# A change to a kernel

A Trainium2 kernel in raw Bass. Each change is traced through the code before it is run; then its result is given, and at the end why.

## The inputs

The reference program's inputs, by name, type and shape:

~~~text
x: float32 [32, 256, 256]
ctx_1024: float32 [32, 256, 256]
L0_xattn_wq: float32 [256, 256]
L0_xattn_bq: float32 [256]
L0_xattn_wk: float32 [256, 256]
L0_xattn_bk: float32 [256]
L0_xattn_wv: float32 [256, 256]
L0_xattn_bv: float32 [256]
L0_xattn_wo: float32 [256, 256]
L0_xattn_bo: float32 [256]
L0_ffn_Wg: float32 [8, 256]
L0_ffn_W1: float32 [8, 512, 256]
L0_ffn_b1: float32 [8, 512]
L0_ffn_A1: float32 [8, 16, 256]
L0_ffn_B1: float32 [8, 512, 16]
L0_ffn_W2: float32 [8, 256, 512]
L0_ffn_b2: float32 [8, 256]
L0_ffn_A2: float32 [8, 16, 512]
L0_ffn_B2: float32 [8, 256, 16]
L0_ffn_W3: float32 [8, 512, 256]
L0_ffn_b3: float32 [8, 512]
L0_ffn_A3: float32 [8, 16, 256]
L0_ffn_B3: float32 [8, 512, 16]
~~~

## The kernel

This version passes the check below. Parts that the changes do not touch are left out, as marked.

~~~python
from contextlib import ExitStack
import concourse.bass as bass
from concourse import mybir
F32 = mybir.dt.float32
BF16 = mybir.dt.bfloat16
U32 = mybir.dt.uint32
I32 = mybir.dt.int32
ALU = mybir.AluOpType
ACT = mybir.ActivationFunctionType
AX_X = mybir.AxisListType.X
P = 128
D = 256
KC = D // P
HEADS = 16
# ... lines 15 to 21 left out
TOK = 512
# ... lines 23 to 25 left out
ROW = D + 4
# ... lines 27 to 34 left out
def halves_matmul(pe, out, lhs, rhs, first, last):
    lhs_hi, lhs_lo = lhs
    rhs_hi, rhs_lo = rhs
    pe.matmul(out, lhs_hi, rhs_hi, start=first, stop=False)
    pe.matmul(out, lhs_lo, rhs_hi, start=False, stop=False)
    return pe.matmul(out, lhs_hi, rhs_lo, start=False, stop=last)
def split_projections(nc, dram, wq_sb):
    with ExitStack() as ctx:
        proj_in = ctx.enter_context(nc.sbuf_tensor("proj_in", [P, 4, KC * D], F32))
        proj_loaded = [ctx.enter_context(nc.semaphore(f"proj_loaded{n}")) for n in range(4)]
        proj_hi = ctx.enter_context(nc.semaphore("proj_hi"))
        proj_lo = ctx.enter_context(nc.semaphore("proj_lo"))
        block = ctx.enter_context(nc.Block())
        part = lambda n: slice(n * KC * D, (n + 1) * KC * D)
        @block.sync
        def _(sp):
            for n in range(4):
                sp.dma_start(proj_in[:, n, :], dram["w_qkvo"][:, part(n)]).then_inc(proj_loaded[n], 16)
            sp.wait_ge(proj_lo, 4)
        @block.scalar
        def _(act):
            for n in range(4):
                act.wait_ge(proj_loaded[n], 16)
                act.copy(wq_sb["hi"][:, part(n)], proj_in[:, n, :]).then_inc(proj_hi, 1)
        @block.vector
        def _(dve):
            for n in range(4):
                dve.wait_ge(proj_hi, n + 1)
                dve.tensor_tensor(wq_sb["lo"][:, part(n)], proj_in[:, n, :], wq_sb["hi"][:, part(n)],
                                  ALU.subtract).then_inc(proj_lo, 1)
def attention(nc, t, dram, wq_sb, NB):
    with ExitStack() as ctx:
        sb = lambda n, s, d: ctx.enter_context(nc.sbuf_tensor(n, s, d))
        pb = lambda n, s, d: ctx.enter_context(nc.psum_tensor(n, s, d))
        sem = lambda n: ctx.enter_context(nc.semaphore(n))
        x_in = [sb(f"x_in{k}", [P, TT, D], F32) for k in range(2)]
        x_res = [sb(f"x_res{k}", [P, TT, D], F32) for k in range(2)]
        xn = sb("xn", [P, TT, D], F32)
        stats = sb("stats", [P, TT, 6], F32)
        mean_var = sb("mean_var", [P, TT, 2], F32)
        rstd = sb("rstd", [P, TT], F32)
        xt_hi = sb("xt_hi", [P, KC, TOK], BF16)
        xt_lo = sb("xt_lo", [P, KC, TOK], BF16)
        ctx_in = [sb(f"ctx_in{k}", [P, KC, TOK], F32) for k in range(2)]
        ct_hi = sb("ct_hi", [P, KC, TOK], BF16)
        ct_lo = sb("ct_lo", [P, KC, TOK], BF16)
        qk = sb("qk", [P, KC, 4, TOK], BF16)
        stack = [sb(f"stack{k}", [P, HEADS, 2, TOK], BF16) for k in range(2)]
        vals = [sb(f"vals{k}", [P, TT, HEADS, 32], F32) for k in range(2)]
        expo = sb("expo", [P, E_RING, 2, D], F32)
        maxes = sb("maxes", [P, TT, HEADS], F32)
        negmax = sb("negmax", [HEADS, 2, TOK], BF16)
        sums_t = [sb(f"sums_t{k}", [P, 2, D], F32) for k in range(2)]
        inverse = sb("inverse", [P, 2, 16], F32)
        heads_n = sb("heads_n", [P, TT, HEADS, DH], F32)
        ht_hi = sb("ht_hi", [P, KC, TOK], BF16)
        ht_lo = sb("ht_lo", [P, KC, TOK], BF16)
        bias_o = sb("bias_o", [P, D], F32)
        power = sb("power", [P, TT], F32)
        hold = sb("hold", [P, 1], F32)
        var_eps = sb("var_eps", [P, TT], F32)
        x1 = [sb(f"x1_{k}", [P, TT, D], F32) for k in range(2)]
        bias_qk = sb("bias_qk", [P, 2, KC], F32)
        bias_v = sb("bias_v", [P, D], F32)
        ident = sb("ident", [P, P], F32)
        ones = sb("ones", [P, P], F32)
        st_bank = [pb(f"st_bank{k}", [P, 2, D], F32) for k in range(2)]
        s_bank = [pb(f"s_bank{k}", [P, 2, D], F32) for k in range(2)]
# ... lines 103 to 109 stand in the diff
        res_loaded = [sem(f"res_loaded{k}") for k in range(2)]
        ln_step = sem("ln_step")
        xn_ready = sem("xn_ready")
        ct_hi_ready = sem("ct_hi_ready")
        ct_lo_ready = sem("ct_lo_ready")
        bank_ready = sem("bank_ready")
        bank_free = sem("bank_free")
        hi_ready = sem("hi_ready")
        unstacked = sem("unstacked")
        stacked = sem("stacked")
        st_ready = sem("st_ready")
        exp_done = sem("exp_done")
# ... lines 122 to 128 stand in the diff
        rstd_ready = sem("rstd_ready")
        res_ready = sem("res_ready")
        ht_hi_ready = sem("ht_hi_ready")
        negmax_ready = sem("negmax_ready")
        negmax_stacked = sem("negmax_stacked")
        x1_stored = [sem(f"x1_stored{k}") for k in range(2)]
        FIRST, EACH = 17, 17
        IN_0, MAX_0, IN_1 = 0, 8, 9
        def fills(q):
            if isinstance(q, int) and q == NB - 2:
                s = FIRST + EACH * q
                return dict(start=s, sums=[s, s + 1, s + 2, s + 3], max=s + 4, turn=s + 5, out=s + 7)
            if isinstance(q, int) and q == NB - 1:
                s = FIRST + EACH * (q - 1) + 9
                return dict(start=s, sums=[s, s + 1, s + 2, s + 3], turn=s + 4, out=s + 6)
            s = FIRST + EACH * q
            return dict(start=s, sums=[s, s + 1, s + 2, s + 3], proj=s + 4, max=s + 10, turn=s + 11,
                        v=s + 13, out=s + 15)
# ... lines 147 to 168 stand in the diff
            def stack_inputs(p, k, proj):
                sp.wait_ge(bank_free, proj + 6 + 2)
                for c in range(KC):
                    sp.dma_start(dram["qk"][k, c], qk[:, c]).then_inc(unstacked, 16)
                sp.wait_ge(unstacked, 16 * KC * (p + 1))
                for u in range(4):
                    for side, half in ((0, u // 2), (1, u % 2)):
                        sp.dma_start(stack[k][DH * u:DH * u + DH, :, side, :],
                                     dram["qk_by_row"][k, 2 * side + half]).then_inc(stacked, 16)
            def stack_max(k, fill):
                sp.wait_ge(bank_free, fill + 1 + 2)
                for n in range(2):
                    sp.dma_start(stack[k][MAX_ROW + n:MAX_ROW + n + 1, :, 0, :], negmax[:, n, :])\
                        .then_inc(negmax_stacked, 16)
            for k in range(2):
# ... lines 184 to 202 stand in the diff
                    stack_inputs(q + 2, k, f["proj"])
                sp.wait_ge(bank_free, f["out"] + 2 + 2)
                sp.dma_start(dram["x1"][q], x1[k][:]).then_inc(x1_stored[k], 16)
            def last():
                for k in range(2):
                    sp.wait_ge(x1_stored[k], 16 * (NB // 2 + 1))
            steady(sp, first, step, last)
        @block.gpsimd
        def _(pool):
            pool.memset(ones[:], 1.0).then_inc(ident_ready, 1)
            pool.wait_ge(ident_ready, 1)
            pool.affine_select(out=ident[:], in_=ones[:], compare_op=ALU.is_equal, fill=0.0, base=0,
# ... lines 215 to 221 stand in the diff
            def split_ctx(p, k):
# ... lines 223 to 231 stand in the diff
                                   ALU.add).then_inc(res_ready, 1)
                if not is_last(q, 2):
                    deviations(q + 2)
                    split_ctx(q + 2, k)
# ... lines 236 to 242 stand in the diff
                return bank[b % 2]
            def weights(n, c, cols):
                at = (n * KC + c) * D
                return tuple(wq_sb[h][:, at + cols.start:at + cols.stop] for h in ("hi", "lo"))
            def project_qk(p, f, b, between=lambda g: None):
                pe.wait_ge(xn_ready, p + 1)
                for c in range(KC):
                    between(c)
                    out = fill(f + c, b + c)
                    for a in range(TT):
                        ins = pe.transpose(out[:, a * P:(a + 1) * P], xn[:, a, c * P:(c + 1) * P], ident[:])
                    ins.then_inc(bank_ready, 1)
                for n in range(2):
                    between(2 + 2 * n)
                    if n == 0:
                        pe.wait_ge(bank_free, f + 4)
                        src = (xt_hi, xt_lo)
                    else:
                        pe.wait_ge(ct_lo_ready, p + 1)
                        src = (ct_hi, ct_lo)
                    for m in range(KC):
                        g = 2 + 2 * n + m
                        if m:
                            between(g)
                        out = fill(f + g, b + g)
                        for c in range(KC):
                            ins = halves_matmul(pe, out[:], weights(n, c, slice(m * P, m * P + P)),
                                                (src[0][:, c, :], src[1][:, c, :]), c == 0, c == KC - 1)
                        ins.then_inc(bank_ready, 1)
            def project_v(f, b):
                for g in range(2):
                    out = fill(f + g, b + g)
                    for half in range(2):
                        a = 2 * g + half
                        tok = slice(a * P, a * P + P)
                        for c in range(KC):
                            ins = halves_matmul(pe, out[:, half * D:(half + 1) * D],
                                                (ct_hi[:, c, tok], ct_lo[:, c, tok]),
                                                weights(2, c, slice(0, D)), c == 0, c == KC - 1)
                    ins.then_inc(bank_ready, 1)
            def row_scores(p, k, u):
                if u == 0:
                    pe.wait_ge(stacked, (p + 1) * 16 * STACK_DMAS)
                pe.wait_ge(max_done, p * SLOTS + u + 1)
                a, h0 = u // 8, 2 * (u % 8)
                keys = slice((a // 2) * D, (a // 2) * D + D)
                for n in range(2):
                    ins = pe.matmul(s_bank[u % 2][:, n, :],
                                    stack[k][0:MAX_ROW, h0 + n, 0, a * P:(a + 1) * P],
                                    stack[k][0:MAX_ROW, h0 + n, 1, keys], start=True, stop=True)
                ins.then_inc(s_ready, 1)
            def turn_maxima(p, f, b):
                out = fill(f, b)
                pe.wait_ge(max_done, (p + 1) * SLOTS + 2)
                for a in range(TT):
                    ins = pe.transpose(out[0:HEADS, a * P:(a + 1) * P], maxes[:, a, :], ident[:])
                ins.then_inc(bank_ready, 1)
            def slot(u):
                return u // 16, (u // 4) % 4, (u // 2) % 2, u % 2
            def col_scores(q, k, u):
                if u == 0:
                    pe.wait_ge(negmax_stacked, (q + 1) * 32)
                pe.wait_ge(exp_done, q * SLOTS + u + 1)
                j, i, c, hh = slot(u)
                keys = slice(j * D + c * P, j * D + c * P + P)
                for n in range(2):
                    h = 4 * i + 2 * hh + n
                    ins = pe.matmul(st_bank[u % 2][:, n, :], stack[k][0:STACK_ROWS, h, 1, keys],
                                    stack[k][0:STACK_ROWS, h, 0, j * D:(j + 1) * D], start=True, stop=True)
                ins.then_inc(st_ready, 1)
            def values(q, k, v):
                u = 2 * v
                j, i, c, _ = slot(u)
                pe.wait_ge(exp_done, q * SLOTS + u + 4)
                g2 = 2 * j + i // 2
                if v == 0:
                    pe.wait_ge(bank_free, fills(q)["start"])
                if i % 2 == 0 and c == 0:
                    pe.wait_ge(sums_ready, 4 * q + g2 + 1)
                for g in range(4):
                    s = (u + g // 2) % E_RING
                    ins = pe.matmul(pv_bank[g2 % 2][32 * g:32 * g + 32, i % 2, :],
                                    vals[k][:, 2 * j + c, 4 * i + g, :], expo[:, s, g % 2, :],
                                    start=(c == 0), stop=(c == 1), tile_position=(0, 32 * g))
                ins.then_inc(pv_done, 1)
            def turn_sums(q, k, n):
                out = fill(fills(q)["sums"][n], bank_of(q, k, "sums", n))
                pe.wait_ge(sums_ready, 4 * q + n + 1 + 2)
                for half in range(2):
                    for i in range(2):
                        at = (2 * half + i) * P
                        ins = pe.transpose(out[:, at:at + P], sums_t[n % 2][:, i, half * P:(half + 1) * P],
                                           ident[:])
                ins.then_inc(bank_ready, 1)
            def turn_heads(q, k):
                f, b = fills(q)["turn"], bank_of(q, k, "turn")
                pe.wait_ge(bank_free, fills(q)["sums"][3] + 1 + 2)
                for c in range(KC):
                    out = fill(f + c, b + c)
                    for a in range(TT):
                        ins = pe.transpose(out[:, a * P:(a + 1) * P],
                                           heads_n[:, a, c * 8:(c + 1) * 8, :].rearrange("p h d -> p (h d)"),
                                           ident[:])
                    ins.then_inc(bank_ready, 1)
            def output(q, k):
                f, b = fills(q)["out"], bank_of(q, k, "out")
                pe.wait_ge(bank_free, fills(q)["turn"] + 2 + 2)
                for g in range(2):
                    out = fill(f + g, b + g)
                    for half in range(2):
                        tok = slice((2 * g + half) * P, (2 * g + half + 1) * P)
                        for c in range(KC):
                            ins = halves_matmul(pe, out[:, half * D:(half + 1) * D],
                                                (ht_hi[:, c, tok], ht_lo[:, c, tok]),
                                                weights(3, c, slice(0, D)), c == 0, c == KC - 1)
                    ins.then_inc(bank_ready, 1)
# ... lines 359 to 368 stand in the diff
                for u in range(SLOTS):
                    col_scores(q, k, u)
                    if u >= LAG and not is_last(q, 1):
                        row_scores(q + 1, 1 - k, u - LAG)
                    if u % 2 == 1 and u > 1:
                        values(q, k, u // 2 - 1)
                    if u % 8 == 6 and u > 8:
                        turn_sums(q, k, u // 8 - 1)
                values(q, k, SLOTS // 2 - 1)
                def trailing(n):
                    if n == 1:
                        turn_sums(q, k, 3)
                    if not is_last(q, 1):
                        row_scores(q + 1, 1 - k, SLOTS - LAG + n)
                trailing(0)
                trailing(1)
                if not is_last(q, 2):
                    project_qk(q + 2, f["proj"], bank_of(q, k, "proj"), lambda g: trailing(2 + g))
                else:
                    for n in range(2, LAG):
                        trailing(n)
                if not is_last(q, 1):
                    turn_maxima(q + 1, f["max"], bank_of(q, k, "max"))
                turn_heads(q, k)
                if not is_last(q, 2):
                    project_v(f["v"], bank_of(q, k, "v"))
                output(q, k)
            steady(pe, first, step, lambda: None)
        @block.scalar
        def _(act):
            act.sem_inc(exp_done, 2)
            act.sem_inc(sums_ready, 2)
            act.wait_ge(loaded, 48)
            def inputs(p, f, b):
                for c in range(KC):
                    act.wait_ge(bank_ready, f + c + 1)
                    act.copy(xt_hi[:, c, :], bank[(b + c) % 2][:]).then_inc(hi_ready, 1)
                for n in range(2):
                    for m in range(KC):
                        g = 2 + 2 * n + m
                        if g == 2 and not (isinstance(p, int) and p == 0):
                            act.wait_ge(unstacked, p * 16 * KC)
                        act.wait_ge(bank_ready, f + g + 1)
                        act.activation(qk[:, m, 2 * n, :], bank[(b + g) % 2][:], ACT.Identity,
                                       bias=bias_qk[:, n, m:m + 1]).then_inc(hi_ready, 1)
            def maxima(p, f, b):
                act.wait_ge(bank_ready, f + 1)
                if not (isinstance(p, int) and p == 0):
                    act.wait_ge(negmax_stacked, p * 32)
                act.mul(negmax[:, 0, :], bank[b % 2][0:HEADS, :], -1.0).then_inc(negmax_ready, 1)
            def exponentials(q, k, u):
                act.wait_ge(st_ready, q * SLOTS + u + 1)
                act.wait_ge(pv_done, q * (SLOTS // 2) + u // 2 + 1)
                act.activation(expo[:, u % E_RING, :, :], st_bank[u % 2][:], ACT.Exp,
                               scale=SCALE).then_inc(exp_done, 1)
            def copy_sums(q, n):
                act.wait_ge(pv_done, q * (SLOTS // 2) + 4 * (n + 1) + E_RING // 2)
                act.wait_ge(bank_ready, fills(q)["sums"][n - 2] + 1 if n > 1 else fills(q)["start"])
                act.copy(sums_t[n % 2][:], pv_bank[n % 2][:]).then_inc(sums_ready, 1)
            def heads_hi(q, k):
                f, b = fills(q)["turn"], bank_of(q, k, "turn")
                for c in range(KC):
                    act.wait_ge(bank_ready, f + c + 1)
                    act.copy(ht_hi[:, c, :], bank[(b + c) % 2][:]).then_inc(ht_hi_ready, 1)
            def first():
                inputs(0, IN_0, IN_0)
                maxima(0, MAX_0, MAX_0)
                inputs(1, IN_1, IN_1)
            def step(q, k):
                f = fills(q)
                for u in range(SLOTS):
                    exponentials(q, k, u)
                    if u % 8 == 3 and u > 8:
                        copy_sums(q, u // 8 - 1)
                copy_sums(q, 3)
                if not is_last(q, 2):
                    inputs(q + 2, f["proj"], bank_of(q, k, "proj"))
                if not is_last(q, 1):
                    maxima(q + 1, f["max"], bank_of(q, k, "max"))
                heads_hi(q, k)
            steady(act, first, step, lambda: None)
        @block.vector
        def _(dve):
# ... lines 452 to 466 stand in the diff
                    ins = dve.bn_stats(stats[:, a, :], x_in[k][:, a, :])
                ins.then_inc(ln_step, 1)
                dve.wait_ge(ln_step, 2 * p + 1)
                dve.memset(hold[:], 0.0)
                for a in range(TT):
                    ins = dve.bn_aggr(mean_var[:, a, :], stats[:, a, :])
                ins.then_inc(ln_step, 1)
                dve.wait_ge(ln_step, 2 * p + 2)
                dve.tensor_scalar(var_eps[:], mean_var[:, :, 1], EPS, None, ALU.add).then_inc(var_ready, 1)
                dve.wait_ge(rstd_ready, p + 1)
                if reads is not None:
                    dve.wait_ge(bank_ready, reads)
                for a in range(TT):
                    ins = dve.tensor_scalar(xn[:, a, :], x_in[k][:, a, :], mean_var[:, a, 0:1],
                                            rstd[:, a:a + 1], ALU.subtract, ALU.mult)
                ins.then_inc(xn_ready, 1)
            def split_ctx(p, k, reads):
                dve.wait_ge(ctx_loaded[k], (p - k) * 8 + 16)
                if reads is not None:
                    dve.wait_ge(bank_ready, reads)
                    dve.wait_ge(ct_lo_ready, p)
                dve.tensor_copy(ct_hi[:], ctx_in[k][:]).then_inc(ct_hi_ready, 1)
            def split_qk(p, f, b, between=lambda g: None):
                for c in range(KC):
                    between(c)
                    dve.wait_ge(hi_ready, 6 * p + c + 1)
                    dve.tensor_tensor(xt_lo[:, c, :], bank[(b + c) % 2][:], xt_hi[:, c, :],
                                      ALU.subtract).then_inc(bank_free, 1)
                for n in range(2):
                    for m in range(KC):
                        g = 2 + 2 * n + m
                        between(g)
                        dve.wait_ge(hi_ready, 6 * p + g + 1)
                        dve.scalar_tensor_tensor(out=qk[:, m, 2 * n + 1, :], in0=bank[(b + g) % 2][:],
                                                 scalar=bias_qk[:, n, m:m + 1], in1=qk[:, m, 2 * n, :],
                                                 op0=ALU.add, op1=ALU.subtract).then_inc(bank_free, 1)
            def keep_v(k, f, b):
                for g in range(2):
                    dve.wait_ge(bank_ready, f + 1 + g)
                    for half in range(2):
                        ins = dve.tensor_tensor(
                            vals[k][:, 2 * g + half, :, 0:DH],
                            bank[(b + g) % 2][:, half * D:(half + 1) * D].rearrange("p (h d) -> p h d", d=DH),
                            bias_v[:].rearrange("p (h d) -> p h d", d=DH), ALU.add)
                    ins.then_inc(bank_free, 1)
            def row_max(p, u, reads=None):
                dve.wait_ge(s_ready, p * SLOTS + u + 1)
                if u == 0 and reads is not None:
                    dve.wait_ge(bank_ready, reads)
                a, h0 = u // 8, 2 * (u % 8)
                dve.tensor_reduce(maxes[:, a, h0:h0 + 2], s_bank[u % 2][:], AX_X, ALU.max)\
                    .then_inc(max_done, 1)
            def maxima(p, f, b):
                dve.wait_ge(negmax_ready, p + 1)
                dve.scalar_tensor_tensor(out=negmax[:, 1, :], in0=bank[b % 2][0:HEADS, :], scalar=-1.0,
                                         in1=negmax[:, 0, :], op0=ALU.mult, op1=ALU.subtract)\
                    .then_inc(bank_free, 1)
            def divide(q, k, n):
                f, b = fills(q)["sums"][n], bank_of(q, k, "sums", n)
                dve.wait_ge(bank_ready, f + 1)
                dve.reciprocal(inverse[:, n % 2], bank[b][:, DH::32]).then_inc(inverse_ready, 1)
                dve.wait_ge(inverse_ready, 4 * q + n + 1)
                j, h = n // 2, 8 * (n % 2)
                dve.tensor_tensor(heads_n[:, 2 * j:2 * j + 2, h:h + 8, :],
                                  bank[b][:].rearrange("p (a h d) -> p a h d", a=2, d=32)[:, :, :, 0:DH],
                                  inverse[:, n % 2].rearrange("p (a h) -> p a h", a=2).unsqueeze(3)
                                  .to_broadcast([P, 2, 8, DH]), ALU.mult).then_inc(bank_free, 1)
            def heads_lo(q, k):
                b = bank_of(q, k, "turn")
                for c in range(KC):
                    dve.wait_ge(ht_hi_ready, KC * q + c + 1)
                    dve.tensor_tensor(ht_lo[:, c, :], bank[(b + c) % 2][:], ht_hi[:, c, :],
                                      ALU.subtract).then_inc(bank_free, 1)
            def output(q, k):
                f, b = fills(q)["out"], bank_of(q, k, "out")
                dve.wait_ge(res_ready, q + 1)
                dve.wait_ge(x1_stored[k], (q - k) * 8 + 16)
                for g in range(2):
                    dve.wait_ge(bank_ready, f + g + 1)
                    dve.tensor_tensor(x1[k][:, 2 * g:2 * g + 2, :],
                                      bank[(b + g) % 2][:].rearrange("p (a d) -> p a d", d=D),
                                      x_res[k][:, 2 * g:2 * g + 2, :], ALU.add).then_inc(bank_free, 1)
# ... lines 549 to 556 stand in the diff
                    row_max(0, u)
                maxima(0, MAX_0, MAX_0)
                split_qk(1, IN_1, IN_1)
                keep_v(1, IN_1 + 6, IN_1 + 6)
            def step(q, k):
                f = fills(q)
# ... lines 563 to 569 stand in the diff
                        divide(q, k, u // 8 - 1)
                def trailing(n):
                    if not is_last(q, 1):
                        row_max(q + 1, SLOTS - LAG + n)
                    if n == 1:
                        divide(q, k, 3)
                trailing(0)
                trailing(1)
                if not is_last(q, 2):
                    split_qk(q + 2, f["proj"], bank_of(q, k, "proj"), lambda g: trailing(2 + g))
                else:
                    for n in range(2, LAG):
                        trailing(n)
                if not is_last(q, 1):
                    maxima(q + 1, f["max"], bank_of(q, k, "max"))
                heads_lo(q, k)
                if not is_last(q, 2):
                    keep_v(k, f["v"], bank_of(q, k, "v"))
                output(q, k)
            steady(dve, first, step, lambda: None)
HALF = UNITS // 2
LORA = (2 * HALF + 5) * P
def lora_products(k):
    def cols(at, n):
        return slice(at, at + n)
    if k == 0:
        return [[(cols(0, P), cols(3 * P, HID), cols(0, HID))],
                [(cols(P, P), cols(3 * P, HID), cols(0, HID))],
                [(cols(2 * P, P), cols(3 * P + HID, HID), cols(0, HID))]]
    second = 5 * P + HID
    return [[(cols(0, P), cols(5 * P, HID), cols(0, HID))]] + [
        [(cols((1 + 2 * u + h) * P, P), cols(second, D), cols(h * D, D)) for h in range(2)] for u in range(2)]
def route(nc, dram, tables, NB):
    with ExitStack() as ctx:
        sb = lambda n, s, d: ctx.enter_context(nc.sbuf_tensor(n, s, d))
        pb = lambda n, s, d: ctx.enter_context(nc.psum_tensor(n, s, d))
        sem = lambda n: ctx.enter_context(nc.semaphore(n))
        gate_w = sb("gate_w", [P, KC, EXPERTS], F32)
        gate_hi = sb("gate_hi", [P, KC, EXPERTS], BF16)
        gate_lo = sb("gate_lo", [P, KC, EXPERTS], BF16)
        x1 = [sb(f"r_x1_{k}", [P, TT, D], F32) for k in range(2)]
        row = [sb(f"row{k}", [P, TT, ROW], F32) for k in range(2)]
        stats = sb("r_stats", [P, TT, 6], F32)
        mean_var = sb("r_mean_var", [P, TT, 2], F32)
        var_eps = sb("r_var_eps", [P, TT], F32)
        rstd = sb("r_rstd", [P, TT], F32)
        power = sb("r_power", [P, TT], F32)
        hold = sb("r_hold", [P, 1], F32)
        hold_pool = sb("r_hold_pool", [P, 4], F32)
        xt_hi = sb("r_xt_hi", [P, KC, TOK], BF16)
        xt_lo = sb("r_xt_lo", [P, KC, TOK], BF16)
        logits = sb("logits", [P, TT, EXPERTS], F32)
        score_max = sb("score_max", [P, TT], F32)
        scores = sb("scores", [P, TT, EXPERTS], F32)
        top = sb("top", [P, TT, 8], F32)
        top_at = sb("top_at", [P, TT, 8], U32)
        top_f = sb("top_f", [P, TT, 2], F32)
        top_sum = sb("top_sum", [P, TT], F32)
        top_inv = sb("top_inv", [P, TT], F32)
        weight = sb("weight", [P, TT, 2], F32)
        token = sb("token", [P, TT], F32)
        picks = sb("picks", [P, TT, 2, EXPERTS], F32)
        mask = sb("mask", [P, TT, EXPERTS], BF16)
        place = sb("place", [P, TT, EXPERTS], F32)
        taken = sb("taken", [P, EXPERTS], F32)
        picked = sb("picked", [P, TT, 2, EXPERTS], F32)
        slot_f = sb("slot_f", [P, TT, 2], F32)
        slot = [sb(f"slot{k}", [P, TT * 2], U32) for k in range(2)]
# ... lines 638 to 642 left out
        before = sb("before", [P, P], BF16)
# ... lines 644 to 649 left out
        earlier = sb("earlier", [P, EXPERTS + 1, EXPERTS], F32)
# ... lines 651 to 660 left out
        const = sem("r_const")
# ... lines 662 to 665 left out
        xn_ready = sem("r_xn_ready")
# ... lines 667 to 683 left out
        cleared = sem("r_cleared")
# ... lines 685 to 690 left out
        def steady(step):
            def run(engine):
                with engine.Fori(0, (NB - 2) // 2) as i:
                    for k in range(2):
                        step(i * 2 + k, i, k)
                for b in range(NB - 2, NB):
                    step(b, b // 2, b % 2)
            return run
        def has(b, ahead):
            return not isinstance(b, int) or b + ahead < NB
        @block.sync
        def _(sp):
            sp.dma_start(gate_w[:], dram["wg"]).then_inc(const_loaded, 16)
            def load(b, i, k):
                sp.wait_ge(xn_ready, b + 1)
                sp.dma_start(x1[k][:], dram["x1"][b]).then_inc(x1_loaded[k], 16)
            def step(b, i, k):
                if has(b, 1):
                    load(b + 1, i + k, 1 - k)
                sp.wait_ge(w_lo_ready, b * HALF + HALF)
                sp.dma_start(w_in[k][:], dram["w_units"][i][:, HALF * k:HALF * k + HALF, :])\
                    .then_inc(w_loaded[k], 16)
                sp.dma_start(lora_in[k][0:RANK, :], dram["lora"][i, k]).then_inc(w_loaded[k], 16)
            load(0, 0, 0)
            sp.wait_ge(zeroed, 1)
            steady(step)(sp)
            sp.wait_ge(const, CONST)
            sp.dma_start(dram["y"][TOKENS:TOKENS + TOK].rearrange("(a p) d -> p a d", p=P),
                         padding[:, :, 0:D]).then_inc(cleared, 16)
            sp.wait_ge(table_ready, 2)
            for k in range(2):
                sp.wait_ge(scattered[k], 16 * 2 * TT * (NB // 2))
            with sp.Fori(0, EXPERTS) as e:
                end = sp.value_load(tables["row_end"][0:1, bass.ds(e, 1)], min_val=0,
                                    max_val=EXPERTS * REGION - TOK)
                sp.dma_start(dram["rows"][bass.ds(end, TOK)].rearrange("(a p) d -> p a d", p=P),
                             padding[:]).then_inc(padded, 16)
            sp.wait_ge(padded, 16 * EXPERTS)
            sp.wait_ge(cleared, 16)
        @block.gpsimd
        def _(pool):
# ... lines 732 to 734 left out
            pool.memset(ones[:], 1.0).then_inc(const, 1)
            pool.memset(ones_b[:], 1.0).then_inc(const, 1)
            pool.memset(padding[:], 0.0).then_inc(const, 1)
            pool.wait_ge(const, 3)
            pool.affine_select(out=ident[:], in_=ones[:], compare_op=ALU.is_equal, fill=0.0, base=0,
                               pattern=[[-1, P]], channel_multiplier=1).then_inc(const, 1)
            pool.affine_select(out=before[:], in_=ones_b[:], compare_op=ALU.is_gt, fill=0.0, base=0,
                               pattern=[[1, P]], channel_multiplier=-1).then_inc(const, 1)
            pool.iota(number[:], pattern=[[1, EXPERTS + 1]], base=0, channel_multiplier=0,
                      allow_small_or_imprecise_dtypes=True).then_inc(const, 1)
# ... lines 745 to 750 left out
            pool.iota(padding[:, :, ROW - 1], pattern=[[P, TT]], base=TOKENS, channel_multiplier=1,
                      allow_small_or_imprecise_dtypes=True).then_inc(const, 1)
            pool.wait_ge(const, 7)
            pool.tensor_copy(taken[:], base[:]).then_inc(const, 1)
            pool.wait_ge(const_loaded, 16)
            pool.tensor_copy(gate_hi[:], gate_w[:]).then_inc(const, 1)
            pool.wait_ge(const, 9)
            pool.tensor_tensor(gate_lo[:], gate_w[:], gate_hi[:], ALU.subtract).then_inc(const, 1)
            pool.memset(power[:], -0.5).then_inc(const, 1)
            pool.wait_ge(const, CONST)
# ... lines 761 to 763 left out
            def step(b, i, k):
# ... lines 765 to 768 left out
                for a in range(TT):
                    for n in range(2):
                        pool.indirect_dma_start(
                            out=dram["rows"],
# ... lines 773 to 780 left out
        def _(pe):
            pe.wait_ge(const, CONST)
            def turn(b, k):
                pe.wait_ge(xn_ready, b + 3)
# ... lines 785 to 824 left out
        def _(act):
# ... lines 826 to 832 left out
            def step(b, i, k):
# ... lines 834 to 842 left out
                act.dma_start(dram["experts"][i][:, :, HALF * k:HALF * k + HALF, :], w_out[k][:])\
# ... lines 844 to 849 left out
            for k in range(2):
                act.wait_ge(w_stored[k], 16 * (NB // 2 + 1))
        @block.vector
        def _(dve):
            dve.sem_inc(xn_ready, 2)
# ... lines 855 to 857 left out
            dve.wait_ge(const, CONST)
# ... lines 859 to 870 left out
            def norm(b, k):
# ... lines 872 to 876 left out
                ins.then_inc(xn_ready, 1)
# ... lines 878 to 969 left out
def experts(nc, dram, tables):
    with ExitStack() as ctx:
        sb = lambda n, s, d: ctx.enter_context(nc.sbuf_tensor(n, s, d))
        pb = lambda n, s, d: ctx.enter_context(nc.psum_tensor(n, s, d))
        sem = lambda n: ctx.enter_context(nc.semaphore(n))
# ... lines 975 to 977 left out
        rows = sb("rows", [P, TT, ROW], F32)
# ... lines 979 to 998 left out
        const = sem("f_const")
# ... lines 1000 to 1020 left out
        def bounds(engine, e):
            return [engine.value_load(tables["tile_start"][0:1, bass.ds(e + n, 1)], min_val=0, max_val=MAX_TILES)
                    for n in range(2)]
        def every_tile(engine, start, tile, end=None):
            with engine.Fori(0, EXPERTS // 2) as i:
                for k in range(2):
                    e = i * 2 + k
                    first, last = bounds(engine, e)
                    start(e, i, k)
                    with engine.Fori(first, last) as T:
# ... lines 1031 to 1036 left out
        def _(sp):
            def load_weights(e, i, k):
                sp.wait_ge(expert_done, e + 1)
                sp.dma_start(w[k][:], dram["experts"][e].rearrange("p h u n -> p h (u n)")).then_inc(w_loaded[k], 16)
                sp.dma_start(b13[k][:], dram["bias13"][e]).then_inc(w_loaded[k], 16)
                sp.dma_start(b2[k][:], dram["bias2"][e].partition_broadcast(P)).then_inc(w_loaded[k], 16)
            def load_rows(T, e, i, k, first):
# ... lines 1044 to 1047 left out
                sp.dma_start(rows[:], dram["rows"][bass.ds(at, TOK)].rearrange("(a p) d -> p a d", p=P))\
# ... lines 1049 to 1052 left out
            sp.dma_start(rows[:], dram["rows"][0:TOK].rearrange("(a p) d -> p a d", p=P)).then_inc(rows_loaded, 16)
        @block.gpsimd
        def _(pool):
            pool.memset(ones[:], 1.0).then_inc(const, 1)
            pool.wait_ge(const, 1)
            pool.affine_select(out=ident[:], in_=ones[:], compare_op=ALU.is_equal, fill=0.0, base=0,
                               pattern=[[-1, P]], channel_multiplier=1).then_inc(const, 1)
            pool.iota(number[:], pattern=[[1, EXPERTS]], base=0, channel_multiplier=0,
                      allow_small_or_imprecise_dtypes=True).then_inc(const, 1)
            pool.sem_inc(g_lo_ready, 2)
            def tile(T, e, i, k, first):
# ... lines 1064 to 1067 left out
                for a in range(TT):
                    pool.wait_ge(y_scaled, T * TT + a + 1)
                    pool.tensor_tensor(hold[:, a:a + 1], ones[:, 0:1], ones[:, 0:1], ALU.subtract)
                    pool.indirect_dma_start(
                        out=dram["y"], out_offset=bass.IndirectOffsetOnAxis(ap=token[:, a:a + 1], axis=0),
# ... lines 1073 to 1078 left out
        def _(pe):
            def turn(T):
                pe.wait_ge(rows_loaded, T * 16 + 16)
                for c in range(KC):
                    for a in range(TT):
                        ins = pe.transpose(x_bank[c][:, a * P:(a + 1) * P], rows[:, a, c * P:(c + 1) * P], ident[:])
                    ins.then_inc(xt_ready, 1)
            def tile(T, e, i, k, first):
# ... lines 1087 to 1098 left out
                for m in range(MC):
                    pe.wait_ge(g_lo_ready, T * MC + m + 3)
                    for a in range(TT):
                        if m == 0:
                            pe.wait_ge(y_read, T * TT + a + 1)
                        tok = slice(a * P, (a + 1) * P)
# ... lines 1105 to 1109 left out
            pe.wait_ge(const, 3)
# ... lines 1111 to 1134 left out
        def _(dve):
            def low(T):
# ... lines 1137 to 1140 left out
                dve.tensor_copy(meta[:], rows[:, :, D:ROW]).then_inc(rows_free, 1)
# ... lines 1142 to 1170 left out
            dve.wait_ge(const, 3)
            low(0)
            every_tile(dve, nothing, tile, end)
def build(nc, ins, out):
    NB = 16
    tokens = lambda a: a.rearrange("b s d -> (b s) d").rearrange("(q a p) d -> q p a d", a=TT, p=P)
    scratch = lambda n, s, d: nc.dram_tensor(n, s, d, kind="Internal").ap()
    dram = dict(ins)
    dram["x"] = tokens(ins["x"])
    dram["x1"] = tokens(out[0:TOKENS].rearrange("(b s) d -> b s d", b=2 * NB))
    dram["y"] = out
    dram["rows"] = scratch("expert_rows", [EXPERTS * REGION, ROW], F32)
    qk = scratch("qk_scratch", [2, 4, D, TOK], BF16)
    dram["qk"] = qk.rearrange("b s (c p) n -> b c p s n", p=P)
    dram["qk_by_row"] = qk.rearrange("b s (h j) n -> b s j h n", j=DH)
    dram["experts"] = scratch("experts_scratch", [EXPERTS, P, 2, UNITS, 512], BF16)
    with ExitStack() as ctx:
        width = 4 * KC * D
        wq_sb = {h: ctx.enter_context(nc.sbuf_tensor(f"proj_{h}", [P, width], BF16)) for h in ("hi", "lo")}
        split_projections(nc, dram, wq_sb)
        attention(nc, None, dram, wq_sb, NB)
    with ExitStack() as ctx:
        tables = {n: ctx.enter_context(nc.sbuf_tensor(n, [P, EXPERTS + 1], I32))
                  for n in ("row_end", "tile_start")}
        route(nc, dram, tables, NB)
        experts(nc, dram, tables)
def lay_out(inputs):
# ... lines 1198 to 1200 left out
    def rows(w):
# ... lines 1202 to 1206 left out
    a["w_qkvo"] = np.concatenate([rows(arr(f"L0_xattn_w{n}")).reshape(P, KC * D) for n in "qkvo"], axis=1)
    a["bias_qk"] = np.ascontiguousarray(
        np.stack([arr("L0_xattn_bq"), arr("L0_xattn_bk")]).reshape(2, KC, P).transpose(2, 0, 1))
    a["bias_v"] = arr("L0_xattn_bv")
    a["bias_o"] = arr("L0_xattn_bo")
    a["wg"] = rows(arr("L0_ffn_Wg"))
    units = [rows(arr(f"L0_ffn_W{n}")).reshape(EXPERTS, P, 2, 512) for n in "132"]
# ... lines 1214 to 1216 left out
    a["lora"] = np.ascontiguousarray(np.stack([
        np.concatenate([fa["1"], fa["3"][:, :, :P], fb["1"], fb["3"]], axis=2),
        np.concatenate([fa["3"][:, :, P:], fa["2"], fb["3"], fb["2"]], axis=2)], axis=1))
    a["bias13"] = np.ascontiguousarray(
        np.stack([arr("L0_ffn_b1"), arr("L0_ffn_b3")]).reshape(2, EXPERTS, MC, P).transpose(1, 3, 0, 2))
# ... lines 1222 to 1228 left out
    ins = {n: nc.dram_tensor(f"in_{n}", a.shape, mybir.dt.from_np(a.dtype), kind="ExternalInput").ap()
           for n, a in arrays.items()}
# ... lines 1231 to 1235 left out
~~~

## The check

Each version is built for the chip and then run in the instruction-level simulator with its race detector on. The run must end, and the outputs must be finite and agree with the reference within bounds. A version can fail by a data race, a semaphore race, a deadlock, NaN or inf, wrong values, a read of memory that it has not written, or a refusal by the build. The simulator fills memory that was never written with NaN and refuses most reads of bytes that still belong to an earlier tile. The race detector takes semaphore waits and drains, with what follows from them, as order. Queue order serves between TensorE's matmuls and transposes, except in the row-tile case below; on another engine it does not order a compute instruction's write after an earlier compute instruction's read, whatever the distance. It also counts as data races, when nothing orders them, two engines on one PSUM bank and 32-partition quadrant, reads included; two matmuls from different row tiles of one tiling mode into one bank and quadrant; and two Pool instructions in which different Q7 cores both read or both write the same 16 partitions, the cores being counted from each operand's start partition. A wait on an engine's compute instruction covers its earlier compute instructions. Most reads of SBUF or PSUM bytes last written under another tensor's name are refused, padding included.

## Change 1, to the kernel above

~~~diff
--- before.py
+++ after.py
@@ -103,7 +103,8 @@
         pv_bank = [pb(f"pv_bank{k}", [P, 2, D], F32) for k in range(2)]
         bank = [pb(f"bank{k}", [P, 512], F32) for k in range(2)]
         loaded = sem("const_loaded")
-        const = sem("const_ready")
+        stack_const = [sem(f"stack_const{k}") for k in range(2)]
+        vals_ones = sem("vals_ones")
         ident_ready = sem("ident_ready")
         x_loaded = [sem(f"x_loaded{k}") for k in range(2)]
         ctx_loaded = [sem(f"ctx_loaded{k}") for k in range(2)]
@@ -122,7 +123,6 @@
         s_ready = sem("s_ready")
         max_done = sem("max_done")
         pv_done = sem("pv_done")
-        cleared = sem("cleared")
         sums_ready = sem("sums_ready")
         inverse_ready = sem("inverse_ready")
         var_ready = sem("var_ready")
@@ -147,22 +147,26 @@
         def bank_of(q, k, step, n=None):
             at = fills(q if isinstance(q, int) else k)[step]
             return (at if n is None else at[n]) % 2
+        PEELED = 4
         block = ctx.enter_context(nc.Block())
         def steady(engine, first, step, last):
             first()
-            with engine.Fori(0, (NB - 2) // 2) as i:
+            with engine.Fori(0, (NB - PEELED) // 2) as i:
                 for k in range(2):
                     step(i * 2 + k, k)
-            for q in range(NB - 2, NB):
+            for q in range(NB - PEELED, NB):
                 step(q, q % 2)
             last()
         def is_last(q, back):
             return isinstance(q, int) and q >= NB - back
+        def constant_rows(engine, k):
+            for n, (rows, side, value) in enumerate(((slice(64, P), 0, 0.0), (slice(64, 96), 1, 0.0),
+                                                     (slice(96, P), 1, 1.0))):
+                if n:
+                    engine.wait_ge(stack_const[k], n)
+                engine.memset(stack[k][rows, :, side, :], value).then_inc(stack_const[k], 1)
         @block.sync
         def _(sp):
-            sp.dma_start(bias_qk[:], dram["bias_qk"]).then_inc(loaded, 16)
-            sp.dma_start(bias_v[:], dram["bias_v"].partition_broadcast(P)).then_inc(loaded, 16)
-            sp.dma_start(bias_o[:], dram["bias_o"].partition_broadcast(P)).then_inc(loaded, 16)
             def load(p, k):
                 sp.dma_start(x_in[k][:], dram["x"][p]).then_inc(x_loaded[k], 16)
                 sp.dma_start(ctx_in[k][:], dram["ctx"][p]).then_inc(ctx_loaded[k], 16)
@@ -184,19 +188,23 @@
                 sp.sem_inc(x1_stored[k], 16)
             def first():
                 load(0, 0)
+                sp.dma_start(bias_qk[:], dram["bias_qk"]).then_inc(loaded, 16)
+                sp.dma_start(bias_v[:], dram["bias_v"].partition_broadcast(P)).then_inc(loaded, 16)
+                sp.dma_start(bias_o[:], dram["bias_o"].partition_broadcast(P)).then_inc(loaded, 16)
                 load(1, 1)
-                sp.wait_ge(const, 1)
                 stack_inputs(0, 0, IN_0)
+                sp.wait_ge(ct_lo_ready, 1)
+                load(2, 0)
+                sp.wait_ge(stack_const[0], 3)
                 stack_max(0, MAX_0)
                 stack_inputs(1, 1, IN_1)
+                sp.wait_ge(stack_const[1], 3)
             def step(q, k):
                 f = fills(q)
                 sp.wait_ge(bank_free, f["start"] + 2)
                 sp.dma_start(x_res[k][:], dram["x"][q]).then_inc(res_loaded[k], 16)
-                if not is_last(q, 2):
-                    sp.wait_ge(xn_ready, q + 1)
-                    sp.wait_ge(ct_lo_ready, q + 1)
-                    load(q + 2, k)
+                if not is_last(q, 3):
+                    load(q + 3, 1 - k)
                 if not is_last(q, 1):
                     stack_max(1 - k, f["max"])
                 if not is_last(q, 2):
@@ -215,7 +223,6 @@
                                pattern=[[-1, P]], channel_multiplier=1).then_inc(ident_ready, 1)
             pool.memset(power[:], -0.5).then_inc(ident_ready, 1)
             pool.wait_ge(ident_ready, 3)
-            pool.wait_ge(loaded, 48)
             def deviations(p):
                 pool.wait_ge(var_ready, p + 1)
                 pool.tensor_tensor(rstd[:], var_eps[:], power[:], ALU.pow).then_inc(rstd_ready, 1)
@@ -223,9 +230,14 @@
                 pool.wait_ge(ct_hi_ready, p + 1)
                 pool.tensor_tensor(ct_lo[:], ctx_in[k][:], ct_hi[:], ALU.subtract).then_inc(ct_lo_ready, 1)
             def first():
-                for p in range(2):
-                    deviations(p)
-                    split_ctx(p, p)
+                deviations(0)
+                split_ctx(0, 0)
+                for k in range(2):
+                    pool.memset(vals[k][:], 1.0).then_inc(vals_ones, 1)
+                deviations(1)
+                split_ctx(1, 1)
+                constant_rows(pool, 1)
+                pool.wait_ge(loaded, 48)
             def step(q, k):
                 pool.wait_ge(res_loaded[k], (q - k) * 8 + 16)
                 pool.tensor_tensor(x_res[k][:], x_res[k][:], bias_o[:].unsqueeze(1).to_broadcast([P, TT, D]),
@@ -236,7 +248,6 @@
             steady(pool, first, step, lambda: None)
         @block.tensor
         def _(pe):
-            pe.wait_ge(const, 1)
             pe.wait_ge(ident_ready, 2)
             def fill(f, b):
                 pe.wait_ge(bank_free, f + 1)
@@ -359,10 +370,12 @@
             def first():
                 project_qk(0, IN_0, IN_0)
                 project_v(IN_0 + 6, IN_0 + 6)
+                pe.wait_ge(stack_const[0], 3)
                 for u in range(SLOTS):
                     row_scores(0, 0, u)
                 turn_maxima(0, MAX_0, MAX_0)
                 project_qk(1, IN_1, IN_1)
+                pe.wait_ge(stack_const[1], 3)
                 project_v(IN_1 + 6, IN_1 + 6)
             def step(q, k):
                 f = fills(q)
@@ -452,15 +465,6 @@
             dve.sem_inc(bank_free, 2)
             dve.sem_inc(max_done, 2)
             dve.sem_inc(pv_done, E_RING // 2)
-            for k in range(2):
-                dve.memset(stack[k][64:P, :, :, :], 0.0)
-                ins = dve.memset(vals[k][:], 1.0)
-            ins.then_inc(cleared, 1)
-            dve.wait_ge(cleared, 1)
-            for k in range(2):
-                ins = dve.memset(stack[k][96:P, :, 1, :], 1.0)
-            ins.then_inc(const, 1)
-            dve.wait_ge(loaded, 48)
             def normalize(p, k, reads):
                 dve.wait_ge(x_loaded[k], (p - k) * 8 + 16)
                 for a in range(TT):
@@ -549,8 +553,11 @@
             def first():
                 normalize(0, 0, None)
                 split_ctx(0, 0, None)
+                dve.wait_ge(loaded, 48)
                 split_qk(0, IN_0, IN_0)
+                dve.wait_ge(vals_ones, 2)
                 keep_v(0, IN_0 + 6, IN_0 + 6)
+                constant_rows(dve, 0)
                 normalize(1, 1, IN_0 + 2)
                 split_ctx(1, 1, IN_0 + 8)
                 for u in range(SLOTS):
@@ -563,7 +570,7 @@
                 for u in range(SLOTS):
                     if u >= LAG and not is_last(q, 1):
                         row_max(q + 1, u - LAG, f["start"])
-                    if u == 12 and not is_last(q, 2):
+                    if u == 0 and not is_last(q, 2):
                         normalize(q + 2, k, f["start"])
                         split_ctx(q + 2, k, f["start"])
                     if u % 8 == 7 and u > 8:
~~~

### Trace

1. Hunks in order.
- H1: `const` is replaced by `stack_const[0..1]` and `vals_ones`.
- H2: `cleared` is removed.
- H3: `PEELED = 4`, so the loop runs q = 0..11 and q = 12..15 are unrolled. New `constant_rows` does three chained memsets into `stack[k]` rows 64..127. The bias DMAs leave the SP head.
- H4: SP `first` gains the bias DMAs, `load(2, 0)` and the `stack_const` waits. `step` now does `load(q + 3, 1 - k)` without the `xn_ready` and `ct_lo_ready` waits.
- H5, H6: Pool's `loaded` wait moves to the end of `first`. Pool memsets `vals` and runs `constant_rows(pool, 1)`.
- H7, H8: PE waits on `stack_const[k] >= 3` instead of `const`.
- H9, H10: DVE's initial memsets go. `loaded`, `vals_ones` and `constant_rows(dve, 0)` enter `first`.
- H11: `normalize(q + 2)` and `split_ctx(q + 2)` move from u == 12 to u == 0.

2. Peeling. `is_last(q, 3)` needs q = 13 as an int, and it is. Loads cover p = 0, 1, 2 in `first` and q + 3 = 3..15 for q = 0..12. `fills(12)` and `fills(13)` take the general branch, start 221 and 238. `bank_of` for int q = 12 gives 221 % 2 = 1, matching `fills(0)` start 17, and for q = 13 gives 0, matching 34. Parities agree.

3. Load counts. Even p goes to buffer 0 and odd p to buffer 1; step q writes buffer 1 - k, the parity of q + 3. The wait `(p - k) * 8 + 16` is 32 for p = 2, 32 for p = 3 and 128 for p = 15 (8 loads). The counts fit, provided the previous load on that semaphore is complete, which step 4 establishes.

4. Does `load(q + 3, 1 - k)` overwrite `x_in` or `ctx_in` while p = q + 1 still reads them? SP first waits `bank_free >= start(q) + 2`. The semaphore is seeded with 2, so fills 0..start(q) - 1 are freed.
- q = 0: 19 means fill 16 is freed by DVE `keep_v(1)`, which follows `normalize(1)` and `split_ctx(1)` on DVE, so those reads are covered. Pool's `ct_lo` read of `ctx_in[1]` is waited on by `pe.wait_ge(ct_lo_ready, 2)` in `project_qk(1)`. PE then raises `bank_ready` for fill 16, which DVE waited on. The chain closes.
- q = 5: the wait covers DVE `output(4)`, after `normalize(6)` and `keep_v` in step 4. PE waited `ct_lo_ready >= 7` in `project_qk(6)` before those fills.
- q = 12: step 11 still projects p = 13, so the same chain holds.

5. `load(2, 0)` in `first`. `stack_inputs(0)` waits `bank_free >= 8`, after DVE `split_qk(0)`, which covers `normalize(0)` and the `ct_hi` copy. `sp.wait_ge(ct_lo_ready, 1)` covers Pool's read of `ctx_in[0]`. Both buffers are free.

6. `normalize(q + 2)` at u == 0.
- `xn` is overwritten after `bank_ready >= start(q)`, which covers the transposes of `project_qk(q + 1)`.
- `ct_hi` is written after the same wait, which covers `project_v`, and after `ct_lo_ready >= p`.
- `var_eps` was last read by `deviations(p - 1)`, and DVE waited `rstd_ready >= p` in the previous `normalize`.
- Pool writes `rstd` after `var_ready >= p + 1`, a later DVE instruction than the last `rstd` read.

7. Could the move deadlock? DVE at u = 0 needs load q + 2, issued in SP step q - 1 behind only `start(q - 1) + 2`, or in `first` for q = 0. It needs `rstd_ready` from Pool step q, which waits on `res_loaded`. SP issues that DMA after `start(q) + 2`, which DVE met in step q - 1. SP must also finish step q - 1, whose waits for `max`, `proj` and `out + 4` are all met by DVE step q - 1. For q = 0, SP needs `stack_const[1] >= 3`, which Pool raises after `split_ctx(1, 1)`, needing only DVE's `first`. No cycle forms.

8. Deadlock in `first`? DVE waits `vals_ones >= 2`, which Pool raises after `split_ctx(0, 0)`, fed by an earlier DVE copy. PE's `stack_const[0]` wait comes after `project_v(6)`; DVE reaches `constant_rows` after `keep_v(0)`, which needs only fills 6 and 7. PE's `stack_const[1]` wait comes after `project_qk(1)`. Pool needs `var_ready >= 2` and `ct_hi_ready >= 2`, which need `bank_ready` 2 and 8, both earlier on PE. All waits are reachable.

9. `constant_rows` contents. Side 0 rows 64..127 are 0, side 1 rows 64..95 are 0, side 1 rows 96..127 are 1. That equals the old final state. The three regions are disjoint, start at partitions 64, 64 and 96, and lie in SBUF, legal for DVE and Pool.

10. Who else writes those rows? `stack_inputs` writes `DH * u : DH * u + DH`. `heads_n` rearranges 8 heads times DH into a transpose of P = 128 columns, so DH = 16 and the rows are 0..63, disjoint from 64..127. Dropping `const` before it is safe. `stack_max` writes row `MAX_ROW + n` of side 0; the definition of `MAX_ROW` is left out. For k = 0 it follows `sp.wait_ge(stack_const[0], 3)`. For `stack[1]`, step 0's `stack_max(1 - k)` follows `sp.wait_ge(stack_const[1], 3)`. Both are ordered after the memsets.

11. Readers of `stack`. `row_scores(0, 0, u)` follows PE's wait for 3. `row_scores(1, 1, ...)` is in step 0, after the wait on `stack_const[1]`. Every constant row is written before its first read.

12. The Pool core rule. The Trainium skill, GPSIMD Engine Reference, warns that consecutive Pool instructions are no barrier between Q7 cores.
- Counting from the start partition, memsets 0 and 1 write partitions 64..79 with core 0. Memset 0 writes 96..111 with core 2 and memset 2 writes them with core 0. The waits for 1 and 2 order these three.
- Do neighbouring instructions conflict? `split_ctx(1, 1)` writes `ct_lo` from partition 0, so core 4 writes partitions 64..79. Memset 0 has `n == 0` and no wait, and writes 64..79 with core 0. Its increment `ct_lo_ready` is never waited on by Pool. Different cores both write the same 16 partitions with nothing ordering them.
- After the block, Pool waits on `loaded` and `res_loaded[0]`, then writes `x_res[0]` from partition 0: core 6 writes 96..111, where memset 2 used core 0. `res_loaded[0]` follows SP's `stack_const[1] >= 3`, so that side closes.
- The leading side stays open. The check states the rule by partitions, with no condition on shared bytes, and lists it beside the PSUM bank rule, which also needs none.

13. `vals` memsets start at partition 0 like their neighbours, with the same core mapping. `keep_v` for both k follows `vals_ones >= 2`, and PE `values` follows through `bank_free`. Closed.

14. Biases. ACT still waits `loaded >= 48`. DVE waits before `split_qk` and `keep_v`; Pool waits before `bias_o` is used. PE keeps `ident_ready >= 2`.

15. Semaphores. `stack_const[k]` has one producer with chained increments. `vals_ones` gets two increments from Pool and one wait for 2. `bank_free` counts are unchanged. One semaphore net is added.

16. Weighing. Loads, counts and waits close. The careful chaining inside `constant_rows` covers the core rule among its three memsets, but not the pair of the `ct_lo` subtract in `split_ctx(1, 1)` and the first memset of `stack[1]` at partition 64. That pair is unordered on every schedule. If the detector applied the rule only to overlapping bytes the version would pass; as the rule is stated, the forecast is a data race on Pool in `first`.

Verdict before the run: it fails with a data race (chance of passing: 42 in 100).

### Result

The version failed with a data race.

~~~text
RaceCondition: Serialization hazard (Pool instruction with Q7 core 4 writing SBUF partitions 64-79 then Pool instruction with Q7 core 0 writing SBUF partitions 64-79): the earlier instruction is Pool instruction #14 and engine Pool is only synchronized with Pool instructions through #13 when the current instruction issues; two Q7 cores both reading, or both writing, the same 16 SBUF partitions at the same time can corrupt data and hang the Pool engine (seen on trn2 hardware). Make the Pool engine wait for the earlier instruction's completion before it issues the current one.
Earlier instruction:
I-301 :  PL TensorTensor wait:S[ct_hi_ready]>=2 out=[dt.bfloat16@ct_lo_set:[[1024, 128], [1, 1024]]] in=[dt.float32@ctx_in1_set:[[1024, 128], [1, 1024]], dt.bfloat16@ct_hi_set:[[1024, 128], [1, 1024]]] op=AluOpType.subtract  update:S[ct_lo_ready]++1
Current instruction:
I-302 :  PL Memset out=[dt.bfloat16@stack1_set+1048576:[[16384, 64], [1024, 16], [1, 512]]] mode=Const constant=0  update:S[stack_const1]++1
~~~

## Trying a fix

Step 12 of the trace found this. Instruction #14 is the `ct_lo` subtract of `split_ctx(1, 1)`, core 4 on partitions 64-79; the current one is the unwaited first `stack[1]` memset, core 0 there. Pool must wait for `ct_lo_ready` 2 between them; the memset's start partition can then stay.

~~~diff
--- before.py
+++ after.py
@@ -237,4 +237,5 @@
                 deviations(1)
                 split_ctx(1, 1)
+                pool.wait_ge(ct_lo_ready, 2)
                 constant_rows(pool, 1)
                 pool.wait_ge(loaded, 48)
~~~

The second increment of `ct_lo_ready` comes from `split_ctx(1, 1)` itself, so the wait covers that subtract and every earlier Pool instruction. It is already issued, so no deadlock arises and no count changes. The chained waits order the three memsets, and `res_loaded[0]` follows `stack_const[1]` at 3 for what comes next. The remaining risk is a fault that the first message hid, in the moved loads or `normalize`, whose chains appear closed. Chance of passing: 89 in 100.

The patched version passed the check.

The run confirms that the added wait for `ct_lo_ready` is enough for the check; the patched version was not run on a chip. It cures the fault with real order. It gives up the overlap of the `ct_lo` subtract with the first `stack[1]` memset on Pool's cores. Calling `constant_rows` for `stack[1]` from DVE would be another place to mend, at the price of that part of the change.

## Why change 1 failed

The deciding rule comes from the check and the message: two Q7 cores, counted from each operand's start partition, must not both read, or both write, the same 16 partitions unordered, even in different tensors. In the passing kernel the same subtract was safe because these memsets ran on DVE and the printed Pool operands of `attention` start at partition 0.

The message says such overlap can corrupt data and hang Pool on trn2.

The trace in hindsight. Step 12 decided it. The result settles the doubt of step 16: the rule needs no shared bytes, since `ct_lo` and `stack[1]` are different tensors. Step 12 also closed the trailing side through `res_loaded[0]` and SP's wait for `stack_const[1] >= 3`. The patched version adds no direct Pool wait for the last memset, and it passed, so the run agrees with that closure. Step 10 rested on the left-out `MAX_ROW` and on `DH` = 16, inferred from a transpose width. The trace named no second fault, and the run showed none.

To carry over. When an instruction whose operand starts at a partition other than 0 is moved onto Pool, check it against the Pool instructions on both sides. Where different Q7 cores, counted from each operand's start partition, both read or both write the same 16 partitions, the later instruction must be ordered after the completion of the earlier one, even when they touch other tensors. A helper that chains only its own instructions does not by itself order its first one after what precedes it, or what follows after its last one.
